# A change to a kernel

A Trainium2 kernel in raw Bass. Each change is traced through the code before it is run; then its result is given, and at the end why.

## The inputs

The reference program's inputs, by name, type and shape:

~~~text
x: float32 [2, 2048, 512]
ctx_1024: float32 [2, 77, 512]
g_xattn: float32 [1]
g_ffn: float32 [1]
L0_xattn_w_q: float32 [512, 512]
L0_xattn_w_k: float32 [512, 512]
L0_xattn_w_v: float32 [512, 512]
L0_xattn_w_o: float32 [512, 512]
L0_ffn_W_fc: float32 [2048, 512]
L0_ffn_ln_w: float32 [2048]
L0_ffn_ln_b: float32 [2048]
L0_ffn_W_proj: float32 [512, 2048]
~~~

## The kernel

This version passes the check below. Parts that the changes do not touch are left out, as marked.

~~~python
import concourse.bass as bass
from concourse import mybir
from contextlib import ExitStack
P = 128
B, T, D = 2, 2048, 512
S = 77
NH, HD = 16, 32
HF = 2048
DB = D // P
HB = HF // P
NP = T // P
HS = NH * S
NJ = -(-HS // P)
HPB = P // HD
VW = HD + 1
# ... lines 16 to 28 left out
QKV_ORDER = ((0, 0), (0, 1), (1, 0))
def heads_of(j):
    return P * j // S, min((P * j + P - 1) // S, NH - 1)
def rows_of(j):
    return min(P, HS - P * j)
SIDE = 6
LAST = 2 * SIDE
def head_at(t, r):
    return SIDE * (r // 2) + 2 * t + r % 2 if t < DB - 1 else LAST + r
def build(nc, x, ctx_t, wq_t, wk_t, wv_t, wo_t, w_ffn, lnw, lnb, gates, out):
# ... lines 39 to 47 left out
    with keep:
        def sb(stack, name, shape, dt=f32):
            return stack.enter_context(nc.sbuf_tensor(name, shape, dt))
        def bank(stack, name, n=1):
            return stack.enter_context(nc.psum_tensor(name, [P, n * 512], f32))
        def sem(name):
            return keep.enter_context(nc.semaphore(name))
# ... lines 55 to 68 left out
        pool_pad = sb(keep, "pool_pad", [P, 1])
        xn = sb(keep, "xn", [P, 2, D])
        st = sb(keep, "st", [P, 2, 6])
        mv = sb(keep, "mv", [P, 2, 2])
        ve = sb(keep, "ve", [P, 2])
        rs = sb(keep, "rs", [P, 2])
        less_mean = sb(keep, "less_mean", [P, 2])
        shift = sb(keep, "shift", [P, 2])
        NT = 2 * NP
        xs_tiles = xs[:].rearrange("p i s d -> p (i s) d")
        g_xn = sb(keep, "g_xn", [P, GT, D])
        g_st = sb(keep, "g_st", [P, GT, 6])
        g_mv = sb(keep, "g_mv", [P, GT, 2])
        g_ve = sb(keep, "g_ve", [P, GT])
        g_xt = sb(keep, "g_xt", [P, 2, DB, GT * P], f16)
        g_rs = sb(keep, "g_rs", [P, GT])
        aseq, ve_ready, rs_ready, xn_ready, shift_ready = (sem("a_" + n) for n in (
            "ln_seq", "ve_ready", "rs_ready", "xn_ready", "shift_ready"))
        s_x1 = sem("x1_loaded")
        pieces, fseq = sem("f_pieces_made"), sem("f_dve_seq")
        gseq, g_ve_ready, g_rs_ready, g_xn_ready, g_xt_prod, g_xt_hi, g_xt_ready = (sem("f_" + n) for n in (
            "ln_seq", "ve_ready", "rs_ready", "xn_ready", "xt_product", "xt_hi", "xt_ready"))
        def norm_x(i, for_act=False):
            for s in range(2):
                last = nc.vector.bn_stats(st[:, s, :], xs[:, ds(i, 1), s, :].rearrange("p a n -> p (a n)"))
            last.then_inc(aseq, 1)
            nc.vector.wait_ge(aseq, 2 * i + 1)
            nc.vector.memset(pad[:], 0.0)
            for s in range(2):
                last = nc.vector.bn_aggr(mv[:, s, :], st[:, s, :])
            last.then_inc(aseq, 1)
            nc.vector.wait_ge(aseq, 2 * i + 2)
            if for_act:
                nc.vector.tensor_scalar(less_mean[:], mv[:, :, 0], -1.0, None, ALU.mult)
            nc.vector.tensor_scalar(ve[:], mv[:, :, 1], LN_EPS, X_SCALE ** -2, ALU.add, ALU.mult).then_inc(ve_ready, 1)
        def scale_x(i):
            nc.vector.wait_ge(rs_ready, i + 1)
            for s in range(2):
                nc.vector.tensor_scalar(xn[:, s, :], xs[:, ds(i, 1), s, :].rearrange("p a n -> p (a n)"),
                                        mv[:, s, 0:1], rs[:, s:s + 1], ALU.subtract, ALU.mult).then_inc(xn_ready, 1)
        def scale_x_on_act(i):
            nc.scalar.wait_ge(shift_ready, i - AHEAD + 1)
            nc.scalar.wait_ge(xt_prod, 2 * i)
            for s in range(2):
                nc.scalar.activation(xn[:, s, :], xs[:, ds(i, 1), s, :].rearrange("p a n -> p (a n)"), ACT.Identity,
                                     bias=shift[:, s:s + 1], scale=rs[:, s:s + 1]).then_inc(xn_ready, 1)
        def norm_group(g, tiles=range(GT), rest=True):
            for tt in tiles:
                last = nc.vector.bn_stats(g_st[:, tt, :], xs_tiles[:, ds(GT * g + tt, 1), :].rearrange("p a n -> p (a n)"))
            if not rest:
                return
            last.then_inc(gseq, 1)
            nc.vector.wait_ge(gseq, 2 * g + 1)
            nc.vector.memset(pad[:], 0.0)
            for tt in range(GT):
                last = nc.vector.bn_aggr(g_mv[:, tt, :], g_st[:, tt, :])
            last.then_inc(gseq, 1)
            nc.vector.wait_ge(gseq, 2 * g + 2)
            nc.vector.tensor_scalar(g_ve[:], g_mv[:, :, 1], LN_EPS, X_SCALE ** -2, ALU.add, ALU.mult).then_inc(g_ve_ready, 1)
        def scale_group(g, tiles=range(GT)):
            nc.vector.wait_ge(g_rs_ready, g + 1)
            for tt in tiles:
                nc.vector.tensor_scalar(g_xn[:, tt, :], xs_tiles[:, ds(GT * g + tt, 1), :].rearrange("p a n -> p (a n)"),
                                        g_mv[:, tt, 0:1], g_rs[:, tt:tt + 1], ALU.subtract, ALU.mult).then_inc(g_xn_ready, 1)
        wsc = sb(keep, "wsc", [P, HB])
        parts = sb(keep, "parts", [P, HB, 6], bf16)
        rest = sb(keep, "rest", [P, 2, HB])
        neg_half = sb(keep, "neg_half", [P, 8])
        ones_h = sb(keep, "ones_h", [P, 1], f16)
        att = ExitStack()
        with att:
            wq = sb(att, "wq", [P, 2, DB, D], f16)
            wo = sb(att, "wo", [P, 2, DB, D], f16)
            kd = sb(att, "kd", [P, 2, 2, HS], f16)
            vd = sb(att, "vd", [P, 2, 2, NJ, 3 * VW], f16)
            xt = sb(att, "xt", [P, 2, DB, 2 * P], f16)
            q = sb(att, "q", [P, 2, DB, 2 * P], f16)
            esc = sb(att, "esc", [P, 1])
            sc = sb(att, "sc", [P, 8])
            osc = sb(att, "osc", [P, 1])
            psum = att.enter_context(nc.psum_tensor("psum", [P, 8 * 512], f32))
            sc_ps = psum[:, 0:3 * 512]
            V1, T0, T1, X0, V0 = (psum[:, 512 * n:512 * (n + 1)] for n in range(3, 8))
            x_in, xt_prod, xt_hi, xt_ready, q_prod, q_hi, q_ready, sc_prod = (sem("a_" + n) for n in (
                "x_in", "xt_product", "xt_hi", "xt_ready", "q_product", "q_hi", "q_ready", "scores_product"))
            wraw = wt[:].rearrange("p k n -> p (k n)").bitcast(f32).rearrange("p (w k n) -> p w k n", w=4, k=DB)
            wq_r, wk_r, wv_r, wo_r = (wraw[:, n] for n in range(4))
            def transpose_x(i, s, to):
                nc.tensor.wait_ge(xn_ready, 2 * i + s + 1)
                for k in range(DB):
                    last = nc.tensor.transpose(to[:, k * P:(k + 1) * P], xn[:, s, k * P:(k + 1) * P], ident[:])
                last.then_inc(xt_prod, 1)
            def project_q(i, half, to, blocks=(0, 1)):
                nc.tensor.wait_ge(xt_ready, 2 * i + 2)
                for t in (2 * half + k for k in blocks):
                    for n, (a, b) in enumerate(QKV_ORDER):
                        for k in range(DB):
                            last = nc.tensor.matmul(to[:, (t % 2) * 2 * P:(t % 2 + 1) * 2 * P],
                                                    wq[:, a, k, t * P:(t + 1) * P], xt[:, b, k, :],
# ... lines 168 to 187 stand in the diff
                               bank_[:, :].rearrange("p (k n) -> p k n", k=DB)).then_inc(xt_hi, 1)
            def x_low(i, s, bank_):
                nc.vector.wait_ge(xt_hi, 2 * i + s + 1)
                nc.vector.tensor_tensor(xt[:, 1, :, s * P:(s + 1) * P], bank_[:, :].rearrange("p (k n) -> p k n", k=DB),
                                        xt[:, 0, :, s * P:(s + 1) * P], ALU.subtract).then_inc(xt_ready, 1)
            def q_high(i, half, bank_):
                nc.scalar.wait_ge(q_prod, 2 * i + half + 1)
                nc.scalar.mul(q[:, 0, 2 * half:2 * half + 2, :],
                              bank_[:, :].rearrange("p (t n) -> p t n", t=2), Q_SHIFT).then_inc(q_hi, 1)
            def q_low(i, half, bank_):
                nc.vector.wait_ge(q_hi, 2 * i + half + 1)
                nc.vector.scalar_tensor_tensor(q[:, 1, 2 * half:2 * half + 2, :].rearrange("p t n -> p (t n)"),
                                               bank_[:, :], Q_SHIFT,
                                               q[:, 0, 2 * half:2 * half + 2, :].rearrange("p t n -> p (t n)"),
                                               ALU.mult, ALU.subtract).then_inc(q_ready, 1)
            tmp = ExitStack()
            with tmp:
                cx = sb(tmp, "cx", [P, DB, 2 * S])
                vs = sb(tmp, "vs", [P, 2, 2, NH, VW], f16)
                spread = sb(tmp, "spread", [P, 3, NJ * P], f16)
                ks = sb(tmp, "ks", [P, DB, 2 * S])
                gate = sb(tmp, "gate", [P, 2])
                mx = sb(tmp, "mx", [P, 8])
                tops = sb(tmp, "tops", [1, 8])
                prod = sb(tmp, "prod", [P, 4])
                KS = 256
                k_ps = psum[:, 0:DB * KS].rearrange("p (t n) -> p t n", t=DB)[:, :, 0:2 * S]
                v_ps = psum[0:S, 1024:2048].rearrange("p (b n) -> p b n", b=2)
                ROW_BANKS = (T0, T1, X0, V0)
                X0_BANKS, Q0_BANKS, X1_BANKS = (T0, T1), (X0, V0), (psum[:, 0:512], psum[:, 512:1024])
                NJH = NJ // 2
                TOPS = ((0, 1, T1), (3, 4, V0), (1, 3, T0), (4, 5, T1))
                s_wq, s_wo, s_wk, s_wv, s_cx, s_small, s_x0 = (sem(n) for n in (
                    "wq_loaded", "wo_loaded", "wk_loaded", "wv_loaded", "ctx_loaded", "small_loaded", "x0_loaded"))
                (ident_made, spread_zero, spread_made, kd_zero, vs_zero, vs_ones, max_q, max_o, max_k, max_v,
                 k_prod, v_prod, rows_prod, rows_read_a, rows_read_v, qseq, oseq, kseq, vseq, pseq, sc_q, sc_k, sc_v,
                 mx_zero, wq_hi, wq_split, k_scaled, kd_hi, kd_lo, vs_hi, vs_lo, th_done, mx_row, top_found, top_spread) = (
                    sem("s_" + n) for n in (
                    "ident_made", "spread_zeroed", "spread_made", "kd_zeroed", "vs_zeroed", "vs_ones", "max_wq", "max_wo", "max_k",
                    "max_v", "k_product", "v_product", "rows_product", "rows_read_act",
                    "rows_read_dve", "wq_seq", "wo_seq", "k_seq", "v_seq", "scales_seq", "wq_scale", "k_scale",
                    "v_scale", "mx_zeroed", "wq_hi", "wq_split", "k_scaled", "kd_hi", "kd_lo", "vs_hi", "vs_lo",
                    "tanh_made", "maxima_in_a_row", "maximum_found", "maximum_spread"))
                def kd_grid(part, r):
                    rows = kd[HD * r:HD * (r + 1), part]
                    pairs = rows[:, :, 0:LAST * S].rearrange("p b (k t q s) -> p b k t q s", k=2, t=DB - 1, q=2)
                    fours = rows[:, :, LAST * S:HS].rearrange("p b (q s) -> p b q s", q=HPB)
                    return pairs[:, :, r // 2, :, r % 2, :], fours[:, :, r, :]
                def k_rows(h):
                    return ks[HD * h:HD * (h + 1)].rearrange("p t (b s) -> p b t s", b=2)
                ROWS = [(part, b, half) for part in range(2) for b in range(2) for half in range(2)]
                with nc.Block() as block:
                    @block.sync
                    def _(sp):
                        sp.dma_start(cx[:], ctx_t.rearrange(blocks, p=P)).then_inc(s_cx, 16)
                        sp.dma_start(wk_r, wk_t.rearrange(blocks, p=P)).then_inc(s_wk, 16)
                        sp.dma_start(wq_r, wq_t.rearrange(blocks, p=P)).then_inc(s_wq, 16)
                        sp.dma_start(xs[:, 0], x_v[:, 0]).then_inc(s_x0, 16)
                        sp.dma_start(wv_r, wv_t.rearrange(blocks, p=P)).then_inc(s_wv, 16)
                        sp.dma_start(wo_r, wo_t.rearrange(blocks, p=P)).then_inc(s_wo, 16)
                        sp.dma_start(lnw_s[:], lnw).then_inc(s_small, 16)
                        sp.dma_start(lnb_s[:], lnb).then_inc(s_small, 16)
                        sp.dma_start(gate[:], gates).then_inc(s_small, 16)
                        sp.dma_start(xs[:, 1], x_v[:, 1]).then_inc(s_x1, 16)
                        sp.dma_start(xs[:, 2], x_v[:, 2]).then_inc(x_in, 16)
                    @block.gpsimd
                    def _(pool):
                        g = nc.gpsimd
                        g.memset(ident[:], 0.0)
                        g.memset(ones[:], 1.0)
                        g.memset(neg_half[:], -0.5)
                        g.memset(ones_h[:], 1.0)
                        g.memset(vs[:], 0.0).then_inc(vs_zero, 1)
                        pool.wait_ge(vs_zero, 1)
                        g.affine_select(out=ident[:], in_=ident[:], compare_op=ALU.not_equal, fill=1.0, base=0,
                                        pattern=[[-1, P]], channel_multiplier=1).then_inc(ident_made, 1)
                        g.memset(vs[:, 0, :, :, HD:VW], W_SCALE).then_inc(vs_ones, 1)
                        for part in range(2):
                            g.memset(kd[:, part].bitcast(f32), 0.0).then_inc(kd_zero, 1)
                        def rstd(i):
                            pool.wait_ge(ve_ready, i + 1)
                            g.tensor_tensor(rs[:], ve[:], neg_half[:, 0:2], ALU.pow).then_inc(rs_ready, 1)
                        def kd_low(h):
# ... lines 271 to 274 left out
                            for b in range(2):
                                g.tensor_tensor(lo[:, b], k[:, b, 0:DB - 1], hi[:, b], ALU.subtract)
                            g.tensor_tensor(lo4, k[:, :, DB - 1], hi4, ALU.subtract).then_inc(kd_lo, 1)
                        rstd(0)
                        pool.wait_ge(rs_ready, 1)
                        for h in range(HPB):
                            kd_low(h)
                        pool.wait_ge(kd_lo, HPB)
# ... lines 283 to 285 left out
                    def _(pe):
# ... lines 287 to 295 left out
                        def spread_top(n, ready, count):
                            c0, c1, bank_ = TOPS[n]
                            pe.wait_ge(ready, count)
                            for c in range(c0, c1):
                                last = mm(bank_[0:1, P * (c - c0):P * (c - c0 + 1)], mx[:, c:c + 1], ident[:],
# ... lines 301 to 303 left out
                            mm(bank_[:, 2 * P:2 * P + c1 - c0], ones[0:1, :], tops[0:1, c0:c1],
                               start=True, stop=True).then_inc(top_spread, 1)
                        def project_v(b):
                            for k in range(DB):
                                last = mm(v_ps[:, b, :], cx[:, k, b * S:(b + 1) * S], wv_r[:, k, :],
# ... lines 309 to 326 left out
                        pe.wait_ge(q_ready, 2)
                        for n, (part, b, half) in enumerate(ROWS):
# ... lines 329 to 331 left out
                            for j in range(NJH * half, NJH * (half + 1)):
                                for slot in range(3):
                                    h = min(heads_of(j)[0] + slot, NH - 1)
                                    last = mm(ROW_BANKS[n % 4][:, (3 * (j - NJH * half) + slot) * VW:][:, 0:VW],
                                              spread[0:S, slot, P * j:P * (j + 1)], vs[0:S, part, b, h, :], start=True, stop=True)
                            last.then_inc(rows_prod, 1)
                        pe.wait_ge(kd_lo, HPB)
                        pe.wait_ge(xt_ready, 4)
                        scores(0, 0, sc_ps)
                    @block.scalar
                    def _(act):
# ... lines 343 to 352 left out
                        for h in range(HPB):
# ... lines 354 to 362 left out
                        a.activation(vs[0:S, 0, :, :, 0:HD], v_ps.rearrange("p b (h c) -> p b h c", c=HD), ACT.Copy,
                                     scale=sc[0:S, 4:5]).then_inc(vs_hi, 1)
                        x_high(1, 0, X1_BANKS[0])
                        x_high(1, 1, X1_BANKS[1])
                        for n, (part, b, half) in enumerate(ROWS):
# ... lines 368 to 373 left out
                    def _(dve):
                        v = nc.vector
                        def find_top(n):
                            c0, c1, bank_ = TOPS[n]
                            dve.wait_ge(mx_row, n + 1)
                            v.tensor_reduce(tops[0:1, c0:c1], bank_[0:1, 0:P * (c1 - c0)].rearrange("p (c k) -> p c k", k=P),
                                            AX.X, ALU.max).then_inc(top_found, 1)
                        def scale_of(n, seq):
                            c0, c1, bank_ = TOPS[n]
                            dve.wait_ge(top_spread, n + 1)
                            v.tensor_scalar(big[:, c0:c1], bank_[:, 2 * P:2 * P + c1 - c0], 1e-30, None, ALU.max).then_inc(seq, 1)
                            dve.wait_ge(seq, 1)
                            v.reciprocal(inv[:, c0:c1], big[:, c0:c1]).then_inc(seq, 1)
                            dve.wait_ge(seq, 2)
                            return v.tensor_scalar(sc[:, c0:c1], inv[:, c0:c1], W_SCALE, None, ALU.mult)
                        def w_low(w, raw, k, scale):
                            return v.scalar_tensor_tensor(w[:, 1, k], raw[:, k], scale, w[:, 0, k], ALU.mult, ALU.subtract)
# ... lines 391 to 396 left out
                        for j in range(NJ):
                            for slot in range(3):
                                r = S * (heads_of(j)[0] + slot) - P * j
                                r0, r1 = max(r, 0), min(r + S, P, HS - P * j)
# ... lines 401 to 436 left out
                        for b in range(2):
                            last = v.scalar_tensor_tensor(vs[0:S, 1, b, :, 0:HD], v_ps[:, b, :].rearrange("p (h c) -> p h c", c=HD),
                                                          sc[0:S, 4:5], vs[0:S, 0, b, :, 0:HD], ALU.mult, ALU.subtract)
# ... lines 440 to 442 left out
                        for n, (part, b, half) in enumerate(ROWS):
                            if n == 5:
                                dve.wait_ge(x_in, 16)
# ... lines 446 to 455 left out
                        v.tensor_scalar(esc[:], prod[:, 0:1], HD ** -0.5 / (X_SCALE * W_SCALE * Q_SHIFT * W_SCALE), None, ALU.mult)
                        v.tensor_scalar(osc[:], prod[:, 1:2], th[:, 0:1], 1.0 / (W_SCALE * W_SCALE), ALU.mult, ALU.mult)
            run = ExitStack()
            with run:
# ... lines 460 to 482 left out
                (maxd, shifted,
                 expd, pt_prod, pt_hi, pt_ready, pv_prod, rcp, normed, ot_prod, ot_hi, ot_ready, o_prod, x_done,
                 wo_hi, wo_lo, abs_done, asum_done, g_prod, tseq, thr_made, w_cmp, w_done, t_cur, pr_zero) = (sem("a_" + n) for n in (
# ... lines 486 to 488 left out
                w_in, wf_in = ([sem(f"a_{n}{k}") for k in range(2)] for n in ("w_in", "wf_in"))
                with nc.Block() as block:
                    @block.sync
                    def _(sp):
                        def load_x(i):
                            sp.dma_start(xs[:, ds(i, 1)], x_v[:, ds(i, 1)]).then_inc(x_in, 16)
# ... lines 495 to 505 left out
                        for c in range(2, 2 * PW):
                            sp.wait_ge(x_in, 16 * c)
                            load_x(c + 2)
                            load_sum(c)
                        with sp.Fori(2 * PW + 2, NP) as i:
                            sp.wait_ge(x_in, 16 * i - 32)
# ... lines 512 to 517 left out
                    def _(pool):
# ... lines 519 to 527 left out
                        def ternarize(m, k):
# ... lines 529 to 537 left out
                            g.tensor_tensor(wt[:, ds(i, 1), :].rearrange("p a n -> p (a n)"), wa[:], wb[:],
                                            ALU.subtract).then_inc(w_done, 1)
                        pool.wait_ge(wo_hi, 1)
                        g.tensor_tensor(wo[:, 1].rearrange("p k n -> p (k n)"), wo_r.rearrange("p k n -> p (k n)"),
                                        wo[:, 0].rearrange("p k n -> p (k n)"), ALU.subtract).then_inc(wo_lo, 1)
# ... lines 543 to 555 left out
                    def _(pe):
                        mm = nc.tensor.matmul
                        def transpose_p(i, s, banks, final=False):
                            pe.wait_ge(expd, 2 * i + s + 1)
                            for c, (j0, j1) in enumerate(PT_BLOCKS):
                                if s == 1 and c == 2 and not final:
                                    pe.wait_ge(q_ready, 2 * i + 4)
# ... lines 563 to 568 left out
                        def weigh_v(i, s):
                            first = [True, True]
                            for j in range(NJ):
                                if j in (0, 4) or j == 8 and s == 0:
                                    pe.wait_ge(pt_ready, 3 * (2 * i + s) + s + j // 4 + 1)
                                h0, h1 = heads_of(j)
                                parts = [(h0, min(h1, 7), 0)] if h0 < 8 else []
                                parts += [(max(h0, 8), h1, 1)] if h1 >= 8 else []
                                for ha, hb, side in parts:
                                    for n, (a, b) in enumerate(QKV_ORDER):
                                        final = n == 2 and (hb == 7 and j == 4 or j == NJ - 1)
                                        last = mm(PV_BANKS[s][side][:, (ha % 8) * VW:(hb % 8 + 1) * VW],
                                                  pt[:, s, a, P * j:P * (j + 1)],
                                                  vd[:, b, s, j, (ha - h0) * VW:(hb - h0 + 1) * VW],
                                                  start=first[side], stop=final, skip_group_check=True)
                                        first[side] = False
# ... lines 585 to 590 left out
                        def project_o(i, s):
                            pe.wait_ge(ot_ready, 2 * i + s + 1)
                            for n, (a, b) in enumerate(QKV_ORDER):
# ... lines 594 to 597 left out
                        def transpose_group(tt, to):
                            pe.wait_ge(g_xn_ready, tt + 1)
                            for k in range(DB):
                                last = nc.tensor.transpose(to[:, k * P:(k + 1) * P], g_xn[:, tt, k * P:(k + 1) * P], ident[:])
                            last.then_inc(g_xt_prod, 1)
                        def one_pair(i, first=False, q_ahead=True, x_ahead=True, gammas=False):
# ... lines 604 to 611 left out
                            if gammas:
                                pe.wait_ge(asum_done, 1)
                                pe.wait_ge(xt_ready, 2 * i + 4)
                                mm(T1[:, 0:2], ones[:], asum2[:], start=True, stop=True).then_inc(g_prod, 1)
                            if q_ahead:
# ... lines 617 to 628 left out
                                pe.wait_ge(q_ready, 2 * i + 3)
# ... lines 630 to 642 left out
                                    transpose_x(i + 2, 0, V1)
                                else:
                                    transpose_group(2, V1)
                                pe.wait_ge(pt_ready, 3 * (2 * i + 1) + 1)
                                if x_ahead:
                                    transpose_x(i + 2, 1, T1)
                                else:
                                    transpose_group(3, T1)
                            weigh_v(i, 1)
                            if first:
                                pe.wait_ge(wo_lo, 1)
                            project_o(i, 0)
                            transpose_o(i, 1)
                        pe.wait_ge(pr_zero, 1)
                        one_pair(0, first=True)
                        with pe.Fori(1, PW) as i:
                            one_pair(i)
                        one_pair(PW, gammas=True)
                        with pe.Fori(PW + 1, NP - 2) as i:
                            one_pair(i)
                        one_pair(NP - 2, x_ahead=False)
                        one_pair(NP - 1, q_ahead=False, x_ahead=False)
                        project_o(NP - 1, 1)
                    @block.scalar
                    def _(act):
                        a = nc.scalar
                        def exp(i, s):
                            act.wait_ge(shifted, 2 * i + s + 1)
                            a.activation(pr[:, s, 0:HS], pr[:, s, 0:HS], ACT.Exp, scale=esc[:]).then_inc(expd, 1)
                        def p_high(i, s, banks):
                            for c, (j0, j1) in enumerate(PT_BLOCKS):
                                act.wait_ge(pt_prod, 3 * (2 * i + s) + c + 1)
                                a.mul(pt[:, s, 0, P * j0:P * j1], banks[c][:, 0:P * (j1 - j0)], P_SCALE).then_inc(pt_hi, 1)
                        def o_high(i, s):
                            act.wait_ge(ot_prod, 2 * i + s + 1)
                            a.mul(ot[:, s, 0].rearrange("p k n -> p (k n)"), OT_BANKS[s][:, :], W_SCALE).then_inc(ot_hi, 1)
                        def group_high(tt, bank_):
                            act.wait_ge(g_xt_prod, tt + 1)
                            a.copy(g_xt[:, 0, :, tt * P:(tt + 1) * P], bank_.rearrange("p (k n) -> p k n", k=DB)).then_inc(g_xt_hi, 1)
                        def abs_sum(i, k):
                            act.wait_ge(wf_in[k], 16 * i + 16)
                            a.activation(wf[:, k], wf[:, k], ACT.Abs,
                                         accum_out=asum[:, 2 * i + k:2 * i + k + 1]).then_inc(abs_done, 1)
                        def one_pair(i, q_ahead=True, x_ahead=True, sums=False, norm_ahead=True):
                            exp(i, 0)
                            if sums and i:
                                abs_sum(i, 0)
                            if q_ahead:
                                q_high(i + 1, 0, V1)
                            p_high(i, 0, PT_BANKS[0] if q_ahead else PT_LAST)
                            exp(i, 1)
                            if not q_ahead:
                                group_high(0, X0)
                                group_high(1, V0)
                            if q_ahead:
                                q_high(i + 1, 1, V0)
                            p_high(i, 1, PT_BANKS[1])
                            o_high(i, 0)
                            if x_ahead:
                                x_high(i + 2, 0, V1)
                                x_high(i + 2, 1, T1)
                            if not q_ahead:
                                group_high(2, V1)
                                group_high(3, T1)
                            if sums:
                                abs_sum(i, 1 if i else 0)
                            o_high(i, 1)
                            if sums and not i:
                                abs_sum(i, 1)
                            if norm_ahead:
                                scale_x_on_act(i + AHEAD)
                        a.copy(wo[:, 0], wo_r).then_inc(wo_hi, 1)
                        for i in range(PW):
                            one_pair(i, sums=True)
                        with act.Fori(PW, NP - 3) as i:
                            one_pair(i)
                        one_pair(NP - 3, norm_ahead=False)
                        one_pair(NP - 2, x_ahead=False, norm_ahead=False)
                        one_pair(NP - 1, q_ahead=False, x_ahead=False, norm_ahead=False)
                    @block.vector
                    def _(dve):
                        v = nc.vector
                        def shift_scores(i, s, banks=sc_ps):
                            n = 2 * (2 * i + s)
                            grids = (banks[:, 0:1024].rearrange("p (k n) -> p k n", k=2)[:, :, 0:SIDE * S].rearrange(
                                         "p k (h c) -> p k h c", h=SIDE),
                                     banks[:, 1024:1024 + HPB * S].rearrange("p (h c) -> p h c", h=HPB))
# ... lines 730 to 742 stand in the diff
                                dve.wait_ge(pt_hi, 3 * (2 * i + s) + c + 1)
                                v.scalar_tensor_tensor(pt[:, s, 1, P * j0:P * j1], banks[c][:, 0:P * (j1 - j0)], P_SCALE,
                                                       pt[:, s, 0, P * j0:P * j1], ALU.mult, ALU.subtract).then_inc(pt_ready, 1)
                        def norm_o(i, s):
                            dve.wait_ge(pv_prod, 2 * i + s + 1)
                            sums, values = PV_BOTH[s][:, :, :, HD], PV_BOTH[s][:, :, :, 0:HD]
                            v.reciprocal(rc[:, s, :].rearrange("p (a h) -> p a h", a=2), sums).then_inc(rcp, 1)
                            dve.wait_ge(rcp, 2 * i + s + 1)
                            v.tensor_tensor(o[:, s, :].rearrange("p (a h c) -> p a h c", a=2, h=8), values,
                                            rc[:, s, :].rearrange("p (a h) -> p a h", a=2).unsqueeze(3).broadcast_to([P, 2, 8, HD]),
                                            ALU.mult).then_inc(normed, 1)
                        def o_low(i, s):
                            dve.wait_ge(ot_hi, 2 * i + s + 1)
                            v.scalar_tensor_tensor(ot[:, s, 1].rearrange("p k n -> p (k n)"), OT_BANKS[s][:, :], W_SCALE,
                                                   ot[:, s, 0].rearrange("p k n -> p (k n)"),
                                                   ALU.mult, ALU.subtract).then_inc(ot_ready, 1)
                        def add_branch(i, s):
                            dve.wait_ge(o_prod, 2 * i + s + 1)
                            tile = xs[:, ds(i, 1), s, :].rearrange("p a n -> p (a n)")
                            v.scalar_tensor_tensor(tile, O_BANKS[s][:, :], osc[:], tile, ALU.mult, ALU.add).then_inc(x_done, 1)
                        def group_low(tt, bank_):
                            dve.wait_ge(g_xt_hi, tt + 1)
                            v.tensor_tensor(g_xt[:, 1, :, tt * P:(tt + 1) * P], bank_.rearrange("p (k n) -> p k n", k=DB),
                                            g_xt[:, 0, :, tt * P:(tt + 1) * P], ALU.subtract).then_inc(g_xt_ready, 1)
                        def thresholds():
                            dve.wait_ge(g_prod, 1)
                            v.tensor_scalar(thr[:, 0, :], T1[:, 0:2], 1.0 / (HF * D), GAMMA_EPS, ALU.mult, ALU.add).then_inc(tseq, 1)
                            dve.wait_ge(tseq, 1)
                            v.tensor_scalar(thr[:, 1, :], thr[:, 0, :], -0.5, None, ALU.mult).then_inc(tseq, 1)
                            dve.wait_ge(tseq, 2)
                            v.tensor_scalar(thr[:, 0, :], thr[:, 1, :], -1.0, None, ALU.mult).then_inc(tseq, 1)
                            dve.wait_ge(tseq, 3)
                            for w in range(2):
                                last = v.tensor_copy(thr_c[:, 8 * w:8 * w + 8, :],
                                                     thr[:, :, w].unsqueeze(1).broadcast_to([P, 8, 2]))
                            last.then_inc(thr_made, 1)
                        def weight_pieces():
                            v.tensor_scalar(wsc[:], lnw_s[:], inv[:, 2:3], G_SCALE, ALU.mult, ALU.mult).then_inc(fseq, 1)
                            dve.wait_ge(fseq, 1)
                            v.tensor_copy(parts[:, :, 0], wsc[:])
                            v.tensor_copy(parts[:, :, 3], lnb_s[:]).then_inc(fseq, 1)
                            dve.wait_ge(fseq, 2)
                            v.tensor_tensor(rest[:, 0, :], wsc[:], parts[:, :, 0], ALU.subtract)
                            v.tensor_tensor(rest[:, 1, :], lnb_s[:], parts[:, :, 3], ALU.subtract).then_inc(fseq, 1)
                            dve.wait_ge(fseq, 3)
                            v.tensor_copy(parts[:, :, 1], rest[:, 0, :])
                            v.tensor_copy(parts[:, :, 4], rest[:, 1, :]).then_inc(fseq, 1)
                            dve.wait_ge(fseq, 4)
                            v.tensor_tensor(parts[:, :, 2], rest[:, 0, :], parts[:, :, 1], ALU.subtract)
                            v.tensor_tensor(parts[:, :, 5], rest[:, 1, :], parts[:, :, 4], ALU.subtract).then_inc(pieces, 1)
                        def one_pair(i, first=False, q_ahead=True, x_ahead=True, norm_ahead=True, gammas=False):
                            if gammas:
                                dve.wait_ge(abs_done, 2 * PW)
                                v.tensor_reduce(asum2[:], asum[:].rearrange("p (w c) -> p w c", w=2), AX.X, ALU.add).then_inc(asum_done, 1)
                            shift_scores(i, 0)
                            if not q_ahead:
                                shift_scores(i, 1, SC_LAST)
                                p_low(i, 0, PT_LAST)
                            if not first:
                                add_branch(i - 1, 1)
                            if gammas:
                                thresholds()
                            if norm_ahead:
                                dve.wait_ge(x_in, 16 * i + 32)
                                if not first:
                                    dve.wait_ge(shift_ready, i)
                                norm_x(i + AHEAD, for_act=True)
                            elif x_ahead:
                                norm_group(0, (0, 1), rest=False)
                            elif q_ahead:
                                norm_group(0, (2, 3))
                            else:
                                scale_group(0, (2, 3))
                                group_low(0, X0)
                            if q_ahead:
                                shift_scores(i, 1)
                                q_low(i + 1, 0, V1)
                                p_low(i, 0, PT_BANKS[0])
                                q_low(i + 1, 1, V0)
                            else:
# ... lines 823 to 845 left out
                        v.memset(pr[:, :, HS:NJ * P], 0.0).then_inc(pr_zero, 1)
# ... lines 847 to 857 left out
        with ffn:
# ... lines 859 to 886 left out
            (picked, c6, c6_out, cwb, c_done,
             z_prod, gelu_done, sq_done, s1_done, s2_done, gw_hi, gw_ready, r_prod, st_prod, sseq, ge_ready, grs_ready,
             r_read, fin, ob_ready, sums_hi, sums_lo, sums_out, x_biased, xh_ready, xl_ready) = (sem("f_" + n) for n in (
# ... lines 890 to 893 left out
            x_turned = [sem("f_x_turned0"), sem("f_x_turned1")]
            stored = [sem("f_stored0"), sem("f_stored1")]
            last_stored = sem("f_last_stored")
# ... lines 897 to 900 left out
            with nc.Block() as block:
# ... lines 902 to 1024 left out
                def _(act):
                    a_ = nc.scalar
                    def x_high(g, tt, first):
# ... lines 1028 to 1030 left out
                        a_.copy(xh[:, 0, tt % 2, :], g_xn[:, tt, :]).then_inc(xh_ready, 1)
                    def gelu(g, h, first):
# ... lines 1033 to 1035 left out
                        a_.activation(gf[:, h % GR], Z[h % NZ][:, :], ACT.Gelu, scale=1.0 / X_SCALE).then_inc(gelu_done, 1)
                    def weigh_high(g, h, first):
# ... lines 1038 to 1040 left out
                        a_.activation(gw[:, 0, h, :], gf[:, h % GR], ACT.Copy, scale=wsc[:, h:h + 1]).then_inc(gw_hi, 1)
                    def square(g, h, first):
                        if not (first and h < 4):
                            act.wait_ge(s2_done, HB * g + h - 3)
                        a_.activation(sq[:, h % 4], gf[:, h % GR], ACT.Square).then_inc(sq_done, 1)
                    def sum_high(g, k, first):
# ... lines 1047 to 1049 left out
                        a_.mul(s12_half[:, 0, k, :], s12[:, k, :], S_SCALE[k]).then_inc(sums_hi, 1)
# ... lines 1051 to 1063 left out
                def _(dve):
                    v = nc.vector
                    def x_low(g, tt):
                        dve.wait_ge(xh_ready, GT * (g - 1) + tt + 1)
                        v.tensor_tensor(xh[:, 1, tt % 2, :], g_xn[:, tt, :], xh[:, 0, tt % 2, :], ALU.subtract).then_inc(xl_ready, 1)
                    def weigh_low(g, h):
                        dve.wait_ge(gw_hi, HB * g + h + 1)
                        v.scalar_tensor_tensor(gw[:, 1, h, :], gf[:, h % GR], wsc[:, h:h + 1], gw[:, 0, h, :],
                                               ALU.mult, ALU.subtract).then_inc(gw_ready, 1)
# ... lines 1073 to 1085 left out
                    def sum_low(g, k):
                        dve.wait_ge(sums_hi, 2 * g + k + 1)
                        v.scalar_tensor_tensor(s12_half[:, 1, k, :], s12[:, k, :], S_SCALE[k], s12_half[:, 0, k, :],
                                               ALU.mult, ALU.subtract).then_inc(sums_lo, 1)
                    def moments(g):
# ... lines 1091 to 1097 left out
                        v.scalar_tensor_tensor(ge[:], SB[:, GT:2 * GT], 1.0 / (HF * S_SCALE[1]), m2[:], ALU.mult, ALU.subtract).then_inc(sums_out, 1)
# ... lines 1099 to 1171 left out
def kernel(**inputs):
# ... lines 1173 to 1179 left out
    heads = [head_at(t, r) for t in range(DB) for r in range(HPB)]
    def by_block(w):
        return np.ascontiguousarray(w.reshape(D, NH, HD)[:, heads].reshape(D, D))
    fc = turned("L0_ffn_W_fc").reshape(DB, P, 2, CW).transpose(0, 2, 1, 3).reshape(8, P, CW)
    proj = turned("L0_ffn_W_proj").reshape(8, 2, P, D).transpose(0, 2, 1, 3).reshape(8, P, CW)
    arrays = {
        "x": np.ascontiguousarray(a("x")),
        "ctx_t": np.ascontiguousarray(a("ctx_1024").reshape(B * S, D).T),
# ... lines 1188 to 1192 left out
        "gates": np.ascontiguousarray(np.broadcast_to(np.stack([a("g_xattn")[0], a("g_ffn")[0]]), (P, 2))),
# ... lines 1194 to 1200 left out
~~~

## The check

Each version is built for the chip and then run in the instruction-level simulator with its race detector on. The run must end, and the outputs must be finite and agree with the reference within bounds. A version can fail by a data race, a semaphore race, a deadlock, NaN or inf, wrong values, a read of memory that it has not written, or a refusal by the build. The simulator fills memory that was never written with NaN and refuses most reads of bytes that still belong to an earlier tile.

## Change 1, to the kernel above

~~~diff
--- before.py
+++ after.py
@@ -168,20 +168,22 @@
                                                     start=(n == 0 and k == 0), stop=(n == 2 and k == DB - 1))
                 if 1 in blocks:
                     last.then_inc(q_prod, 1)
+            def score_tile(s, t, k, to):
+                rows, h0 = slice(2 * HD * k, 2 * HD * (k + 1)), head_at(t, 2 * k)
+                c0 = 512 * k + 2 * t * S if t < DB - 1 else 1024 + 2 * k * S
+                return [(to[:, c0:c0 + 2 * S], q[rows, a, t, s * P:(s + 1) * P], kd[rows, b, s, h0 * S:(h0 + 2) * S])
+                        for a, b in QKV_ORDER]
+            def side_by_side(upper, lower):
+                for n, pair in enumerate(zip(upper, lower)):
+                    for out_, q_, k_ in pair:
+                        last = nc.tensor.matmul(out_, q_, k_, start=(n == 0), stop=(n == 2))
+                return last
             def scores(i, s, to):
                 nc.tensor.wait_ge(q_ready, 2 * i + 2)
-                for t in range(DB - 1):
-                    for n, (a, b) in enumerate(QKV_ORDER):
-                        for k in range(2):
-                            rows, h0 = slice(2 * HD * k, 2 * HD * (k + 1)), SIDE * k + 2 * t
-                            last = nc.tensor.matmul(to[:, 512 * k + 2 * t * S:512 * k + 2 * (t + 1) * S],
-                                                    q[rows, a, t, s * P:(s + 1) * P], kd[rows, b, s, h0 * S:(h0 + 2) * S],
-                                                    start=(n == 0), stop=(n == 2))
-                last.then_inc(sc_prod, 1)
-                for n, (a, b) in enumerate(QKV_ORDER):
-                    last = nc.tensor.matmul(to[:, 1024:1024 + HPB * S], q[:, a, DB - 1, s * P:(s + 1) * P],
-                                            kd[:, b, s, LAST * S:HS], start=(n == 0), stop=(n == 2))
-                last.then_inc(sc_prod, 1)
+                side_by_side(score_tile(s, 3, 0, to), score_tile(s, 0, 1, to))
+                side_by_side(score_tile(s, 0, 0, to), score_tile(s, 3, 1, to)).then_inc(sc_prod, 1)
+                side_by_side(score_tile(s, 1, 0, to), score_tile(s, 1, 1, to))
+                side_by_side(score_tile(s, 2, 0, to), score_tile(s, 2, 1, to)).then_inc(sc_prod, 1)
             def x_high(i, s, bank_):
                 nc.scalar.wait_ge(xt_prod, 2 * i + s + 1)
                 nc.scalar.copy(xt[:, 0, :, s * P:(s + 1) * P],
@@ -730,13 +732,13 @@
                             tops = (mxs[:, s, 0:LAST].rearrange("p (k h) -> p k h", k=2), mxs[:, s, LAST:NH])
                             shifted_to = (pr[:, s, 0:LAST * S].rearrange("p (k h c) -> p k h c", k=2, h=SIDE),
                                           pr[:, s, LAST * S:HS].rearrange("p (h c) -> p h c", h=HPB))
-                            for side in range(2):
-                                dve.wait_ge(sc_prod, n + side + 1)
+                            for side in (1, 0):
+                                dve.wait_ge(sc_prod, n + 2 - side)
                                 v.tensor_reduce(tops[side], grids[side], AX.X, ALU.max).then_inc(maxd, 1)
                             dve.wait_ge(maxd, n + 1)
-                            v.tensor_tensor(shifted_to[0], grids[0], tops[0].unsqueeze(3).broadcast_to([P, 2, SIDE, S]), ALU.subtract)
+                            v.tensor_tensor(shifted_to[1], grids[1], tops[1].unsqueeze(2).broadcast_to([P, HPB, S]), ALU.subtract)
                             dve.wait_ge(maxd, n + 2)
-                            v.tensor_tensor(shifted_to[1], grids[1], tops[1].unsqueeze(2).broadcast_to([P, HPB, S]),
+                            v.tensor_tensor(shifted_to[0], grids[0], tops[0].unsqueeze(3).broadcast_to([P, 2, SIDE, S]),
                                             ALU.subtract).then_inc(shifted, 1)
                         def p_low(i, s, banks):
                             for c, (j0, j1) in enumerate(PT_BLOCKS):
~~~

### Trace

1. The diff, hunk by hunk.
   - Hunk 1a adds `score_tile(s, t, k, to)`. It returns three (out, q, kd) operand triples for 64 contraction rows and 154 output columns.
   - Hunk 1b adds `side_by_side(upper, lower)`, which alternates matmuls of two tiles and returns the last one.
   - Hunk 1c rewrites `scores`. The t = 3 tile is split into two 64-row halves and issued first, and `sc_prod` still gets two increments.
   - Hunk 2 reverses the sides in `shift_scores`: bank 2 of the scores first, then banks 0 and 1. It touches `sc_prod`, `maxd`, `shifted`, `mxs` and `pr`.

2. Operands of `score_tile`, with S = 77, SIDE = 6, LAST = 12.
   - For t = 0, k = 1: rows 64:128, `head_at(0, 2)` = 6*1 + 0 + 0 = 6, kd columns 462:616, output 512:666. The removed code used `SIDE * k + 2 * t` = 6 and `512 * k + 2 * t * S` = 512, which is the same.
   - For t = 2, k = 0: `head_at(2, 0)` = 4, output 308:462, inside bank 0.
   - For t = 3, k = 0: h0 = 12, kd columns 924:1078, output 1024:1178.
   - For t = 3, k = 1: `head_at(3, 2)` = 14, kd columns 1078:1232 with HS = 1232, output 1178:1332, inside bank 2, which ends at 1536.
   - The last column touched equals HS exactly, so nothing goes out of bounds.

3. Does halving the contraction for t = 3 lose terms? `kd_grid` puts head LAST + r in partitions 32r:32r+32, through `fours[:, :, r, :]`. Heads 12 and 13 live in rows 0:64 and heads 14 and 15 in rows 64:128. The rest is zero from `g.memset(kd[:, part].bitcast(f32), 0.0)`. The old full-height matmul added zeros from the other half, so the values agree. The columns of `grids[1]`, 1024:1332 viewed as four heads of 77, still receive heads 12 to 15 in order.

4. Legality. q and kd share the same `rows` slice, starting at partition 0 or 64, both f16. The output is f32 with 154 columns in one bank. The removed code already had 64-row operands at these starts for t = 0..2. The Python is sound: `zip` gives pairs of triples, the inner loop unpacks each, and `last` is set before `return`.

5. Accumulation flags. Each tile runs n = 0, 1, 2 with start at 0 and stop at 2. By PSUM — Partial Sum Buffer in the Trainium skill, a starting matmul clears the bits of the whole bank on the quadrants that it writes, here all four. The question is whether a start lands on an open group.
   - Call 1: upper (3,0) in bank 2, lower (0,1) in bank 1.
   - Call 2: upper (0,0) in bank 0, lower (3,1) in bank 2. The group (3,0) had its stop in call 1.
   - Call 3: (1,0) in bank 0 and (1,1) in bank 1, both earlier groups closed.
   - Call 4: (2,0) in bank 0 and (2,1) in bank 1, likewise.
   - Within each call the two open groups are in different banks. Clearing bits leaves finished data in place. The new interleaving never clears a group that still has a matmul to come.

6. Row tiles in one bank. Upper tiles use row groups 0:64 and lower tiles 64:128, and such matmuls can overlap. The same page says that different row tiles must not write one bank at once. Banks 0 and 1 are each written by only one row half within `scores`. Bank 2 is written by both halves: the last upper (3,0) matmul, n = 2, and the first lower (3,1) matmul, n = 0.
   - The issue order around that point is U(3,0,n2) bank 2, L(0,1,n2) bank 1, U(0,0,n0) bank 0, L(3,1,n0) bank 2.
   - U(0,0,n0) uses the same row half as U(3,0,n2), so it must stream behind it. L(3,1,n0) comes after U(0,0,n0) and also behind L(0,1,n2) in its own half. TensorE: Matmul & The Clock Gate gives starts and ends of matmuls as monotone in program order.
   - L(3,1,n0) therefore starts only once U(3,0,n2) has finished streaming 154 columns, and its output follows. The margin is pipeline order, with no semaphore between the two. The pages do not give the drain times of the two row halves. The pairing keeps them from running together; a detector that ignores this order could still object. This stays a residual risk, not an established fault.

7. `sc_prod`. For n = 2*(2i+s), the first increment rides L(3,1,n2), after all of bank 2. Matmuls complete in order, so U(3,0) is done too. The second rides L(2,1,n2), after banks 0 and 1. Totals stay at two per call.
   - On DVE, side = 1 waits n + 2 - 1 = n + 1, then reads bank 2. Side = 0 waits n + 2, then reads banks 0 and 1.
   - First trip, i = 0, s = 0: waits 1 and 2. With s = 1: n = 2, waits 3 and 4. Middle, i = 5, s = 0: n = 20, waits 21 and 22. Last, i = 15, s = 1: n = 62, waits 63 and 64.
   - While DVE reduces bank 2, calls 3 and 4 write banks 0 and 1 only. No TensorE write meets that read in one bank.

8. `maxd`. The first increment now comes from the reduce into `tops[1]`. `wait_ge(maxd, n + 1)` precedes the subtract with `tops[1]`, and `wait_ge(maxd, n + 2)` precedes the one with `tops[0]`. Each reader waits for its own producer, so no stale statistic is read. Had only one half of the reversal been made, this would fail; both halves are present.

9. `shifted` now rides the side 0 subtract, issued last. The side 1 subtract precedes it on DVE's strict FIFO, just as the unsignalled side 0 one did. `wait_ge(shifted, 2 * i + s + 1)` before `exp` still follows both. The output shapes, [P, 4, 77] and [P, 2, 6, 77], match their grids and broadcasts. Each subtract has one PSUM input and one SBUF input.

10. Earlier users of the banks. `scores` has one internal wait, `q_ready`, before the first matmul, in both versions. Moving bank 2 to the front passes no wait. In setup, `kd_lo` and `xt_ready` 4 are waited for before `scores(0, 0, sc_ps)`. X1_BANKS are released by that `xt_ready`. The release of the old v_ps bank, through lines left out, is placed ahead of the call for either order. For `SC_LAST` both sides use the same offsets; its definition is left out.

11. Deadlock. The first `sc_prod` increment depends on nothing that DVE does after its wait. Counts per pair are unchanged for `maxd`, `shifted` and `sc_prod`, so no waiter can starve.

12. Weighing. Addresses, head order, flags and counts all hold. The riskiest access is L(3,1,n0) writing bank 2 after the other row half's U(3,0,n2). It is separated by the second call, `side_by_side(score_tile(s, 0, 0, to), score_tile(s, 3, 1, to))`, whose upper matmul queues behind U(3,0,n2). The forecast is a pass, with a bank conflict reported there as the main alternative.

Verdict before the run: it passes the check (chance of passing: 82 in 100).

### Result

The version failed with a data race.

~~~text
PsumBankConflict: PSUM bank conflict (core 0): PE WRITE(psum) and the earlier PE WRITE(psum) both use PSUM bank 2, partitions 0-31, and nothing orders them: the earlier instruction is PE instruction #222 and engine PE is only synchronized with PE instructions through #157. PSUM collision: two Tensor Engine matmuls from different row tiles (stationary operands at SBUF partitions 0 and 64, tiling mode 64x128) write the same PSUM bank quadrant (partitions 0-127 and 0-127) without ordering. The PE array runs different row tiles of one tiling mode concurrently; on trn2 this is NRT error 1004 (PSUM_COLLISION) at 4 or more fp32 columns per matmul and silently wrong sums at 1-2 columns.
Prior Instruction I-364 :  PE Matmult out=[dt.float32@psum_set+1024:[[4096, 128], [1, 154]]] in=[dt.float16@kd_set+924:[[4928, 64], [1, 154]], dt.float16@q_set+1792:[[2048, 64], [1, 128]]] start_tensor_calc=False stop_tensor_calc=True tile_size=(64, 128) tile_position=(0, 0) 
Current Instruction I-367 :  PE Matmult out=[dt.float32@psum_set+1178:[[4096, 128], [1, 154]]] in=[dt.float16@kd_set+316470:[[4928, 64], [1, 154]], dt.float16@q_set+131840:[[2048, 64], [1, 128]]] start_tensor_calc=True stop_tensor_calc=False tile_size=(64, 128) tile_position=(64, 0) 
~~~

## Trying a fix

Step 6 names this pair: I-364 is U(3,0,n2), columns 1024:1178 of bank 2, and I-367 is L(3,1,n0), columns 1178:1332. Queue order does not separate row tiles 0 and 64. A completion wait between the first two `side_by_side` calls must, since the spare bank columns cannot hold either half.

~~~diff
--- before.py
+++ after.py
@@ -152,4 +152,5 @@
             x_in, xt_prod, xt_hi, xt_ready, q_prod, q_hi, q_ready, sc_prod = (sem("a_" + n) for n in (
                 "x_in", "xt_product", "xt_hi", "xt_ready", "q_product", "q_hi", "q_ready", "scores_product"))
+            half_prod = sem("a_scores_half_product")
             wraw = wt[:].rearrange("p k n -> p (k n)").bitcast(f32).rearrange("p (w k n) -> p w k n", w=4, k=DB)
             wq_r, wk_r, wv_r, wo_r = (wraw[:, n] for n in range(4))
@@ -181,5 +182,6 @@
             def scores(i, s, to):
                 nc.tensor.wait_ge(q_ready, 2 * i + 2)
-                side_by_side(score_tile(s, 3, 0, to), score_tile(s, 0, 1, to))
+                side_by_side(score_tile(s, 3, 0, to), score_tile(s, 0, 1, to)).then_inc(half_prod, 1)
+                nc.tensor.wait_ge(half_prod, 2 * i + s + 1)
                 side_by_side(score_tile(s, 0, 0, to), score_tile(s, 3, 1, to)).then_inc(sc_prod, 1)
                 side_by_side(score_tile(s, 1, 0, to), score_tile(s, 1, 1, to))
~~~

The increment rides L(0,1,n2), issued after U(3,0,n2), and matmuls complete in order, so the wait covers both before bank 2 changes row half. `scores` runs once per (i, s) in order, as `sc_prod` already assumes, so `2 * i + s + 1` matches, and the next increment follows the wait. One semaphore is added. The main risk is the next call's U(3,0) against L(3,1), whose ordering likely rests on left-out waits for DVE's reads. Chance of passing: 88 in 100.

The patched version passed the check.

The run confirms that one wait between the first two `side_by_side` calls orders the two row tiles; the patched version was not run on a chip. The patch cures the fault but orders slightly more than needed: U(0,0,n0) is held too, and the wait also covers L(0,1,n2). The increment could ride U(3,0,n2), with the wait just before L(3,1,n0). That the next call is ordered was guessed from left-out lines.

## Why change 1 failed

The rule comes from the Trainium skill's PSUM page: different row tiles may not access one bank at once, and software must synchronize them. Disjoint columns do not help.

The full-height t = 3 matmul of the earlier kernel had no second row tile writing bank 2.

On a chip, an actual overlap gives error 1004 at 154 columns. Whether these two, spaced by other matmuls, would overlap was not tried on a chip.

The trace in hindsight. Step 6 went wrong. It found the exact pair, then let the intervening matmuls stand for an ordering: "it must stream behind it" and "The pairing keeps them from running together". In-order starts and ends do not exclude overlap, since the TensorE page shows row tiles starting about 4 ns apart. The PSUM rule quoted in the same step asks for software synchronization, and `side_by_side` contains no wait; the only one in `scores` was `wait_ge(q_ready, 2 * i + 2)`, before everything. That was enough to call the data race.

The unknown drain times of the two row halves were a reason to ask for a semaphore, not to rely on pipeline order. Step 12 repeated the error by naming the second `side_by_side` call as a separation. The addresses of step 2, the flags of step 5 and the counts of step 7 hold.

To carry over. When matmuls from different row tiles of one tiling mode write one PSUM bank and quadrant, look for a semaphore wait, direct or through another engine, or an explicit drain, that puts the last write of one row tile before the first write of the other. Disjoint columns, queue order and matmuls issued in between do not replace it.
